# A change to a kernel

A Trainium2 kernel in raw Bass. Each change is traced through the code before it is run; then its result is given, and at the end why.

## The inputs

From the reference program:

~~~python
kernel_name = 'mk_early_fusion_d2_tok_img512_r4_1bf166'
~~~

The reference program's inputs, by name, type and shape:

~~~text
x: float32 [32, 3, 96, 96]
txt: float32 [32, 77, 128]
L0_tok_W_main: float32 [64, 768]
L0_tok_b_main: float32 [64]
L0_tok_W_sx: float32 [16, 768]
L0_tok_b_sx: float32 [16]
L0_tok_W_sy: float32 [16, 768]
L0_tok_b_sy: float32 [16]
L0_tok_ln_g: float32 [128]
L0_tok_ln_b: float32 [128]
L0_attn_qkv1_w: float32 [128, 384]
L0_attn_qkv2_w: float32 [128, 384]
L0_attn_proj_w: float32 [128, 128]
L0_attn_conv1_w: float32 [16, 6]
L0_attn_conv1_b: float32 [16]
L0_attn_conv2_w: float32 [4, 16]
L0_attn_conv2_b: float32 [4]
L0_attn_chain_logit: float32 []
L0_ffn_Wg: float32 [128, 8]
L0_ffn_W1: float32 [8, 128, 256]
L0_ffn_b1: float32 [8, 256]
L0_ffn_W2: float32 [8, 256, 128]
L0_ffn_b2: float32 [8, 128]
L1_attn_Wq: float32 [128, 128]
L1_attn_bq: float32 [128]
L1_attn_Wk: float32 [128, 128]
L1_attn_bk: float32 [128]
L1_attn_Wv: float32 [128, 128]
L1_attn_bv: float32 [128]
L1_attn_Wo: float32 [128, 128]
L1_attn_bo: float32 [128]
L1_attn_rel_k: float32 [137, 16]
L1_attn_rel_v: float32 [137, 16]
L1_ffn_router_w: float32 [128, 8]
L1_ffn_router_b: float32 [8]
L1_ffn_Wi: float32 [8, 128, 512]
L1_ffn_Wh: float32 [8, 128, 512]
L1_ffn_b: float32 [8, 512]
L1_ffn_Wo: float32 [8, 128, 128]
L1_ffn_bo: float32 [8, 128]
~~~

## The kernel

This version passes the check below. Parts that the changes do not touch are left out, as marked.

~~~python
from contextlib import ExitStack, contextmanager
import numpy as np
import concourse.bass as bass
from concourse import mybir
F32 = mybir.dt.float32
F16 = mybir.dt.float16
ALU = mybir.AluOpType
ACT = mybir.ActivationFunctionType
AX_X = mybir.AxisListType.X
B = 32
NT = 36
TX = 77
N = NT + TX
D = 128
H = 8
DK = D // H
LN_EPS = 1e-5
BANK = 512
HB = 4
class Steps:
    def __init__(self, engine, sem, loop=0, per=0):
        self.engine, self.sem, self.base, self.per, self.n = engine, sem, loop * per, per, 0
    def done(self, instruction):
        instruction.then_inc(self.sem, 1)
        self.n += 1
        self.engine.wait_ge(self.sem, self.base + self.n)
    def close(self):
        assert self.n == self.per, (self.n, self.per)
class Phase:
# ... lines 30 to 37 left out
    def sb(self, name, shape, dtype=F32):
        return self.ctx.enter_context(self.nc.sbuf_tensor(f"{self.name}_{name}", shape, dtype))
    def sem(self, name):
        self.sems.append(self.nc.alloc_semaphore(f"{self.name}_{name}"))
        return self.sems[-1]
    def block(self):
        return self.nc.Block()
# ... lines 45 to 65 left out
def tokenize(nc, h, ps, ident, eps, dram):
    CW = 14
    with Phase(nc, "tok") as ph:
# ... lines 69 to 72 left out
        bias = ph.sb("bias", [D, 1])
# ... lines 74 to 78 left out
        loads, txt_in, out_ready, tokT_ready, rows_ready = (ph.sem(s) for s in (
            "loads", "txt_in", "out_ready", "tokT_ready", "rows_ready"))
        var_ready, std_ready, stats_done, dve_step = (ph.sem(s) for s in (
            "var_ready", "std_ready", "stats_done", "dve_step"))
        weights_in = ph.sem("weights_in")
        IB = [11, 11, 10]
        with ph.block() as block:
            @block.sync
            def _(sp):
                sp.dma_start(wv[:], dram["tok_wv"]).then_inc(weights_in, 16)
                sp.dma_start(xv[:], dram["x_v"]).then_inc(loads, 16)
                sp.dma_start(wh[:], dram["tok_wh"]).then_inc(weights_in, 16)
                sp.dma_start(xh[:], dram["x_h"]).then_inc(loads, 16)
                sp.dma_start(bias[:], dram["tok_bias"]).then_inc(weights_in, 16)
                sp.dma_start(gain[:], dram["tok_gain"].partition_broadcast(NT)).then_inc(weights_in, 16)
                sp.dma_start(shift[:], dram["tok_shift"].partition_broadcast(NT)).then_inc(weights_in, 16)
                sp.dma_start(h[NT:N, :, :], dram["txt"].rearrange("b t d -> t b d")).then_inc(txt_in, 16)
                sp.wait_ge(txt_in, 16)
            @block.tensor
            def _(pe):
                pe.wait_ge(weights_in, 80)
                pe.wait_ge(loads, 32)
                b0 = 0
                for k, nb in enumerate(IB):
                    out = ps[:, k, 0:nb * NT]
                    for p in range(4):
                        for c in range(3):
                            pe.matmul(out, wv[:, p, c, :], xv[:, c, 6 * b0:6 * (b0 + nb), p:p + 11:2],
                                      start=(p == 0 and c == 0), stop=False)
                    for p in range(4):
                        for c in range(3):
                            last = pe.matmul(out, wh[:, p, c, :], xh[:, c, b0:b0 + nb, p:p + 11:2, :],
                                             start=False, stop=(p == 3 and c == 2))
                    last.then_inc(out_ready, 1)
                    b0 += nb
                pe.wait_ge(tokT_ready, 3)
                for b in range(B):
                    tr = pe.transpose(ps[0:NT, b // 4, (b % 4) * D:(b % 4 + 1) * D], tokT[:, b * NT:(b + 1) * NT], ident[:])
                    if b % 4 == 3:
                        tr.then_inc(rows_ready, 1)
            @block.scalar
            def _(act):
                b0 = 0
                for k, nb in enumerate(IB):
                    act.wait_ge(out_ready, k + 1)
                    act.activation(tokT[:, b0 * NT:(b0 + nb) * NT], ps[:, k, 0:nb * NT], ACT.Identity,
                                   bias=bias[:]).then_inc(tokT_ready, 1)
                    b0 += nb
                act.wait_ge(var_ready, 1)
                act.activation(t["std"][:], t["var"][:], ACT.Sqrt, bias=eps[0:NT]).then_inc(std_ready, 1)
            @block.vector
            def _(dve):
                steps = Steps(dve, dve_step)
                for k in range(8):
                    dve.wait_ge(rows_ready, k + 1)
                    steps.done(dve.tensor_copy(tok[:, 4 * k:4 * k + 4, :],
                                               ps[0:NT, k, :].rearrange("p (b d) -> p b d", d=D)))
                ln_statistics(dve, steps, tok, NT, t, var_ready, std_ready, stats_done)
                wide = [NT, B, D]
                steps.done(dve.tensor_tensor(tok[:], tok[:], t["mean"][:].unsqueeze(2).broadcast_to(wide), ALU.subtract))
# ... lines 139 to 147 stand in the diff
        with ph.block() as block:
            @block.vector
            def _(dve):
                steps = Steps(dve, dve_step)
                ln_statistics(dve, steps, h, N, t, var_ready, std_ready, stats_done)
                for b in range(B):
                    dve.tensor_scalar(hn[:, b, :], h[:, b, :], t["mean"][:, b:b + 1], t["rstd"][:, b:b + 1],
                                      ALU.subtract, ALU.mult).then_inc(rows_ready, 1)
            @block.tensor
            def _(pe):
                for b in range(B):
                    pe.wait_ge(rows_ready, b + 1)
                    tr = pe.transpose(ps[:, b // 4, (b % 4) * N:(b % 4 + 1) * N], hn[:, b, :], ident[0:N, 0:N])
                    if b % 4 == 3:
                        tr.then_inc(turned, 1)
            @block.scalar
            def _(act):
                act.wait_ge(var_ready, 1)
                act.activation(t["std"][:], t["var"][:], ACT.Sqrt, bias=eps[0:N]).then_inc(std_ready, 1)
                for k in range(B // 4):
                    act.wait_ge(turned, k + 1)
                    act.activation(hT[:, 4 * k:4 * k + 4, :], ps[:, k, 0:4 * N].rearrange("p (b n) -> p b n", n=N),
                                   ACT.Copy).then_inc(moved, 1)
                act.wait_ge(moved, B // 4)
def signal(engine, instruction, sem, count):
    instruction.then_inc(sem, 1)
    engine.wait_ge(sem, count)
def after(engine, sem, count):
    if count > 0:
        engine.wait_ge(sem, count)
def logic_attention(nc, h, hT, ps, ident, dram):
    W = H * N
    R, G, C = 16, 7, 6
    RING, SAVED = 8, 5
    UNITS, STEPS, PAIRS = 15, 8, 4
    HALF = HB * N
    CA, CB, GA, X, Y = 0, 2, 4, 6, 7
    SCORED = (1, 3, 4, 6)
    maps = nc.dram_tensor("la_maps", (SAVED, N, C, W), F32, kind="Internal").ap()
    with Phase(nc, "la") as ph:
        sb = ph.sb
# ... lines 189 to 193 left out
        b1, b2, w_chain = sb("b1", [128, 1]), sb("b2", [128, 1]), sb("w_chain", [N, 1])
        one, tiny = sb("one", [128, 1]), sb("tiny", [128, 1])
        w1, w2 = sb("w1", [128, 4, 16]), sb("w2", [128, 4, 4, 2])
        q, k = sb("q", [128, 2, 2 * N]), sb("k", [128, 2 * N])
        V1, V2 = sb("V1", [N, 5, D]), sb("V2", [N, D])
        P, PT = sb("P", [N, 2, 2, W]), sb("PT", [N, 2, W])
        S, ST = sb("S", [N, 4, 2, W]), sb("ST", [N, 2, W])
        Cr, Cl = sb("Cr", [N, 3, W]), sb("Cl", [N, W])
        pairs, left = sb("pairs", [128, RING, W]), sb("left", [32, 2, W])
        hid, opened = sb("hid", [128, 4, 2, HALF]), sb("opened", [128, 2, 2, HALF])
        gate = sb("gate", [N, 4, W])
# ... lines 205 to 207 left out
        top, total, inv = sb("top", [N, 2, H]), sb("total", [N, 2 * H]), sb("inv", [N, 2 * H])
# ... lines 209 to 214 left out
        s = {n: ph.sem(n) for n in names}
        ring = [ph.sem(f"ring{i}") for i in range(RING)]
        left_in = [ph.sem(f"left_in{i}") for i in range(2)]
        S_saved, ln_saved = ([ph.sem(f"{n}{i}") for i in range(2)] for n in ("S_saved", "ln_saved"))
        gates_in = [ph.sem(f"gates_in{i}") for i in range(2)]
# ... lines 220 to 230 left out
        def banks(bank, parts=N):
# ... lines 232 to 242 left out
        with ph.block() as block:
            @block.sync
            def _(sp):
                for tile, name in loads:
                    sp.dma_start(tile[:], dram[name]).then_inc(s["consts_in"], 16)
                sp.dma_start(w_chain[:], dram["la_chain"].partition_broadcast(N)).then_inc(s["consts_in"], 16)
# ... lines 249 to 309 left out
            def _(pool):
                pool.memset(pairs[:], 0.0).then_inc(s["zeroed"], 1)
                pool.memset(left[:], 0.0).then_inc(s["zeroed"], 1)
                for p in PERIODS:
                    m, c, f, z = p - 1, p, p + 2, p + 3
                    if ok(f):
                        pool.wait_ge(s["inv_ready"], f + 1)
                        for i in range(2):
                            x = by_head(P[:, f % 2, i])
                            pool.tensor_tensor(x, x, per_head(inv[:, i * H:(i + 1) * H]), ALU.mult).then_inc(s["P_ready"], 1)
                    if ok(c):
                        after(pool, s["soft_ready"], c)
                        pool.tensor_tensor(diff[:], S[:, c % 4, 1], S[:, c % 4, 0], ALU.subtract).then_inc(s["diff_ready"], 1)
                    if ok(m):
                        pool.wait_ge(s["mix_step"], 5 * m + 3)
                        pool.tensor_tensor(soft[:], soft[:], Cr[:, m % 3], ALU.add).then_inc(s["two_terms"], 1)
                    if ok(z):
                        for i in range(2):
                            pool.wait_ge(s["top_ready"], 2 * z + i + 1)
                            if i == 0:
                                after(pool, s["prod_made"], 2 * (z - 1))
                            pool.tensor_tensor(by_head(P[:, z % 2, i]), by_head(S[:, z % 4, i]), per_head(top[:, i]),
                                               ALU.subtract).then_inc(s["shifted"], 1)
                    if ok(m):
                        pool.wait_ge(s["E_inv"], m + 1)
                        x = by_head(mix[:, m % 2])
                        pool.tensor_tensor(x, x, per_head(mix_inv[:]), ALU.mult).then_inc(s["E_ready"], 1)
            @block.tensor
            def _(pe):
                def conv(c, g):
# ... lines 340 to 344 left out
                    for i in range(4 if g < G else 1):
# ... lines 346 to 351 left out
                        rows = slice(32 * i, 32 * i + 32)
# ... lines 353 to 550 left out
            def _(dve):
                def sums(f):
# ... lines 553 to 556 left out
                    dve.reciprocal(inv[:], total[:]).then_inc(s["inv_ready"], 1)
# ... lines 558 to 646 left out
                def add_output(e):
                    dve.wait_ge(s["out_made"], e + 1)
                    dve.tensor_tensor(h[:, e, :], ps[0:N, Y, 256:256 + D], h[:, e, :], ALU.add).then_inc(s["added"], 1)
# ... lines 650 to 653 left out
                dve.wait_ge(s["consts_in"], ALL_IN)
# ... lines 655 to 661 left out
                for p in PERIODS:
# ... lines 663 to 677 left out
                        straight_scores(z, 1)
                    if ok(c):
                        absolute(c)
                    if ok(f):
                        turned_softmax(f)
                        values(f)
                    if ok(m):
                        mix_total_of(m)
                    if ok(e):
                        turned_mix(e)
                    if ok(f):
                        transported(f)
                    if ok(e):
                        attended(e)
                    if ok(p + 4):
# ... lines 693 to 727 stand in the diff
                pe.wait_ge(s["gate_ready"], 1)
                for k in range(2):
# ... lines 730 to 781 stand in the diff
                dve.tensor_tensor(gate[:], scores, peak[:].unsqueeze(2).broadcast_to(wide), ALU.subtract).then_inc(s["shifted"], 1)
# ... lines 783 to 789 stand in the diff
                for k in range(2):
                    for r in range(TOP // 8):
                        steps.done(dve.max(best[:, k, r, :], left[:, k, :]))
                        steps.done(dve.match_replace(left[:, k, :], best[:, k, r, :], left[:, k, :], -1.0))
                    steps.done(dve.max(best[:, k, TOP // 8, :], left[:, k, :]))
                    last = best[:, k, TOP // 8, TOP % 8 - 1:TOP % 8]
                    steps.done(dve.tensor_scalar(above[:, k, :], rows[:, k, :], last, None, ALU.is_gt))
                    steps.done(dve.tensor_scalar(equal[:, k, :], rows[:, k, :], last, None, ALU.is_equal))
                    steps.done(dve.tensor_reduce(room[:, k:k + 1], above[:, k, :], AX_X, ALU.add))
                    steps.done(dve.tensor_scalar(room[:, k:k + 1], room[:, k:k + 1], -1.0, float(TOP), ALU.mult, ALU.add))
                    steps.done(dve.tensor_tensor_scan(rank[:, k, :], ones[:], equal[:, k, :], 0.0, ALU.mult, ALU.add))
# ... lines 801 to 822 stand in the diff
    SCALE_COLS = 2
    G4 = -(-N // 4)
    CHUNK = 8
    CHUNKS = -(-N // CHUNK)
    HALVES = ((0, 16), (16, G4))
    Q4 = 4
    with Phase(nc, "ra") as ph:
        sb = ph.sb
        weights = sb("weights", [N, H, B, N])
        q_room = sb("q_room", [128, 2 * B * N])
        k_room = sb("k_room", [128, 4 * G4 * B])
        V = sb("V", [N, B, D])
        w_q, w_k, w_v, w_out = (sb(n, [D, D]) for n in ("w_q", "w_k", "w_v", "w_out"))
        b_q, b_k, b_v, b_out = sb("b_q", [D, 1]), sb("b_k", [D, 1]), sb("b_v", [N, D]), sb("b_out", [N, D])
        rel_k, q_scale, q_bias = sb("rel_k", [D, J]), sb("q_scale", [D, 2]), sb("q_bias", [D, 2])
        half_mask = sb("half_mask", [D, 2])
        top, total, inv = sb("top", [N, 2, H]), sb("total", [N, 2, H]), sb("inv", [N, 2, H])
# ... lines 840 to 851 left out
        s = {n: ph.sem(n) for n in names}
        loads = [(w_q, "ra_w_q"), (w_k, "ra_w_k"), (w_v, "ra_w_v"), (w_out, "ra_w_out"), (b_q, "ra_b_q"), (b_k, "ra_b_k"),
                 (rel_k, "ra_rel_k"), (q_scale, "ra_q_scale"), (half_mask, "ra_half_mask")]
        rows = [(b_v, "ra_b_v"), (b_out, "ra_b_out")]
# ... lines 856 to 862 left out
        with ph.block() as block:
            @block.sync
            def _(sp):
                for tile, name in loads:
                    sp.dma_start(tile[:], dram[name]).then_inc(s["consts_in"], 16)
                for tile, name in rows:
                    sp.dma_start(tile[:], dram[name].partition_broadcast(N)).then_inc(s["consts_in"], 16)
                sp.wait_ge(s["scores_made"], B)
                for part in (slice(0, N - 1), slice(N - 1, N)):
                    sp.dma_start(rel_v[part], dram["ra_rel_v"][part]).then_inc(s["tables_in"], 16)
                sp.dma_start(pick, dram["ra_pick"]).then_inc(s["tables_in"], 16)
            @block.gpsimd
            def _(pool):
                pool.wait_ge(s["consts_in"], ALL_IN)
                pool.tensor_tensor(h[:], h[:], b_out[:].unsqueeze(1).broadcast_to([N, B, D]), ALU.add).then_inc(s["bias_added"], 1)
                for b in range(B):
                    pool.wait_ge(s["inv_ready"], b + 1)
                    zb = by_head(z[:, b % 4])
                    pool.tensor_tensor(zb, zb, inv[:, b % 2].unsqueeze(2).broadcast_to([N, H, N]), ALU.mult).then_inc(s["normed"], 1)
            @block.tensor
            def _(pe):
                def project(c):
# ... lines 885 to 887 left out
                    bank, images = 3 * (c % 2), hT[:, Q4 * c:Q4 * c + Q4, :].rearrange("p b n -> p (b n)")
                    pe.matmul(ps[:, bank, 0:Q4 * N], w_q[:], images, start=True, stop=True).then_inc(s["q_made"], 1)
                    pe.matmul(ps[:, bank + 1, 0:Q4 * N], w_k[:], images, start=True, stop=True)
                    for i in range(Q4):
                        mm = pe.matmul(ps[0:N, bank + 2, i * D:(i + 1) * D], hT[:, Q4 * c + i, :], w_v[:], start=True, stop=True)
                    mm.then_inc(s["kv_made"], 1)
                def far_scores(u):
# ... lines 895 to 897 left out
                    for i, at in enumerate(queries(u)):
                        for j in range(4):
                            rows4 = slice(32 * j, 32 * j + 32)
                            mm = pe.matmul(ps[0:N, 4 * (u % 2) + j, i * 64:(i + 1) * 64], rel_k[rows4, N - 1 - at:J - at],
                                           q[rows4, :, :, at], start=True, stop=True)
                    mm.then_inc(s["far_made"], 1)
                def scores(b):
                    if b >= 1:
                        pe.wait_ge(s["shifted"], b)
# ... lines 907 to 911 left out
                    for t in range(2):
                        for j in range(4):
                            mm = pe.matmul(ps[0:N, j, t * N:(t + 1) * N], weights[:, 2 * j + t, b, :], ident[0:N, 0:N],
                                           start=False, stop=True, skip_group_check=True)
                    mm.then_inc(s["scores_made"], 1)
                def turn(b):
                    pe.wait_ge(s["normed"], b + 1)
                    if b >= 2:
                        pe.wait_ge(s["weights_ready"], b - 1)
                    for hd in range(H):
                        tr = pe.transpose(ps[0:N, 4 + 2 * (b % 2) + hd // HB, hd % HB * N:(hd % HB + 1) * N],
                                          z[:, b % 4, hd * N:(hd + 1) * N], ident[0:N, 0:N])
                    tr.then_inc(s["turned"], 1)
                def far_values(v):
                    if v >= 4:
                        pe.wait_ge(s["y2_dve"] if v % 2 else s["y2_act"], (v - 4) // 2 + 1)
                    for g in range(2 * v, min(2 * v + 2, G4)):
                        for r in range(4):
                            at = 4 * g + r
                            if at < N:
                                mm = pe.matmul(ps[32 * r:32 * r + 32, v % 4, g % 2 * 256:(g % 2 + 1) * 256], rel_v[:, at * DK:at * DK + 32],
                                               weights[:].rearrange("k h b n -> k (h b) n")[:, :, at], start=True, stop=True)
                    mm.then_inc(s["y2_made"], 1)
                def place(c):
                    lo, hi = HALVES[c]
# ... lines 937 to 941 left out
                    for hd in range(H):
                        for r in range(4):
                            n = len(range(4 * lo + r, min(4 * hi, N), 4))
                            mm = pe.matmul(ps[:, 4 + r, 0:n * B], pick[32 * r:32 * r + DK, hd, :],
                                           y2[32 * r:32 * r + DK, 0:n, hd * B:(hd + 1) * B], start=(hd == 0), stop=(hd == H - 1))
                    mm.then_inc(s["pick_made"], 1)
                def near_values(c):
                    if c >= 2:
                        pe.wait_ge(s["yT_ready"], c - 1)
                    bank = 3 * (c % 2)
                    for i in range(Q4):
                        b = Q4 * c + i
                        for t in range(2):
                            for j in range(4):
                                mm = pe.matmul(ps[32 * j:32 * j + 32, bank + t, i * N:(i + 1) * N], V[:, b, 32 * j:32 * j + 32],
                                               weights[:, 2 * j + t, b, :], start=True, stop=True)
                    mm.then_inc(s["near_made"], 1)
                def outputs(c):
                    pe.wait_ge(s["yT_ready"], c + 1)
                    if c >= 2:
                        pe.wait_ge(s["added"], c - 1)
                    for i in range(Q4):
                        mm = pe.matmul(ps[0:N, 3 * (c % 2) + 2, i * D:(i + 1) * D], yT[:, c % 2, i * N:(i + 1) * N], w_out[:],
                                       start=True, stop=True)
                    mm.then_inc(s["out_made"], 1)
                pe.wait_ge(s["consts_in"], ALL_IN)
# ... lines 968 to 1000 left out
            def far_values_out(v):
                n = len(range(2 * v, min(2 * v + 2, G4)))
                lo = 2 * v % 16
                return y2[:, lo:lo + n, :], ps[:, v % 4, 0:n * 256].rearrange("p (g x) -> p g x", g=n)
            def placed(c, r):
                lo, hi = HALVES[c]
# ... lines 1007 to 1009 left out
            def _(act):
# ... lines 1011 to 1021 left out
                for b in range(B + 2):
# ... lines 1023 to 1025 left out
                    if b >= 2:
                        act.wait_ge(s["turned"], b - 1)
                        bank = 4 + 2 * (b % 2)
# ... lines 1029 to 1071 left out
                def add(c):
                    dve.wait_ge(s["out_made"], c + 1)
                    part = h[:, Q4 * c:Q4 * c + Q4, :]
                    dve.tensor_tensor(part, ps[0:N, 3 * (c % 2) + 2, :].rearrange("p (b d) -> p b d", d=D), part,
                                      ALU.add).then_inc(s["added"], 1)
# ... lines 1077 to 1110 left out
def lstm_experts(nc, h, hT, ps, ident, eps, dram, out):
    E, K, T = 8, 2, B
    C = K * N
    P = E // 2
# ... lines 1115 to 1119 left out
    with Phase(nc, "ls") as ph:
        sb = ph.sb
# ... lines 1122 to 1125 left out
            def _(sp):
                sp.dma_start(w_in[:], dram["ls_w_in"]).then_inc(w_in_loaded, 16)
                sp.dma_start(w_rec[:], dram["ls_w_rec"]).then_inc(w_rec_loaded, 16)
# ... lines 1129 to 1135 left out
        bias = sb("bias", [D, E, 4])
# ... lines 1137 to 1154 left out
        wide = [N, T, E]
        with ph.block() as block:
# ... lines 1157 to 1162 left out
                    sp.dma_start(tile[:], dram[name]).then_inc(s["consts_in"], 16)
# ... lines 1164 to 1201 left out
            def _(pe):
# ... lines 1203 to 1213 left out
                for i, m in enumerate((mask, wmask)):
                    pe.wait_ge(s["masks_ready"], i + 1)
                    for k in range(4):
                        tr = pe.transpose(ps[:, i, k * N:(k + 1) * N], m[:, 8 * k:8 * k + 8].rearrange("p t e k -> p (t e k)"),
# ... lines 1218 to 1221 left out
                for t in range(T):
                    for e in range(E):
# ... lines 1224 to 1228 left out
                        for j in range(4):
                            out_j = ps[:, n % 3 * 2 + j // 2, j % 2 * 256:j % 2 * 256 + C]
                            for w, x in PASSES:
                                mm = pe.matmul(out_j, w_in_parts[:, w, e, j, :], xm[:, t % 2, e, :, x, 0:N],
                                               start=((w, x) == PASSES[0]), stop=(t == 0 and (w, x) == PASSES[-1]))
                            if t:
# ... lines 1235 to 1238 left out
                                for w, x in PASSES:
                                    mm = pe.matmul(out_j, w_rec_parts[:, w, e, j, :], state_parts[:, x, e], start=False,
# ... lines 1241 to 1249 left out
            def _(act):
                def turn(i, dst):
                    act.wait_ge(s["turned_made"], i + 1)
                    act.activation(dst, ps[:, i, 0:4 * N].rearrange("p (k n) -> p k n", k=4), ACT.Copy).then_inc(s["turned_ready"], 1)
                def gate(n, j):
# ... lines 1255 to 1263 left out
                def high_part(q):
                    act.wait_ge(s["state_ready"], q + 1)
                    act.activation(state_parts[:, 0, q % P * 2:q % P * 2 + 2].rearrange("p e c -> p (e c)"), state[:],
                                   ACT.Copy).then_inc(s["high_ready"], 1)
                by_part = hT_parts[:].rearrange("p t i n -> p i t n")
                act.activation(by_part[:, 0, :, 0:N], hT[:], ACT.Copy).then_inc(s["hT_high"], 1)
                act.wait_ge(w_in_loaded, 16)
                act.activation(w_in_parts[:, 0], w_in[:], ACT.Copy).then_inc(s["w_in_high"], 1)
                act.wait_ge(w_rec_loaded, 16)
                act.activation(w_rec_parts[:, 0], w_rec[:], ACT.Copy).then_inc(s["w_rec_high"], 1)
# ... lines 1274 to 1278 left out
                act.wait_ge(s["consts_in"], 48)
# ... lines 1280 to 1297 left out
            def _(dve):
                steps = Steps(dve, s["dve_step"])
# ... lines 1300 to 1355 left out
                for k in range(K):
                    chosen = mask[:, :, :, k]
# ... lines 1358 to 1403 left out
def build(nc, dram, out):
    with ExitStack() as ctx:
        def sb(name, shape):
            return ctx.enter_context(nc.sbuf_tensor(name, shape, F32))
        h = sb("h", [N, B, D])
        hT = sb("hT", [D, B, N])
        ident = sb("ident", [128, 128])
        eps = sb("eps", [128, 1])
        ps = ctx.enter_context(nc.psum_tensor("ps", [128, 8, BANK], F32))
        const_in = ctx.enter_context(nc.semaphore("const_in"))
        eps_set = ctx.enter_context(nc.semaphore("eps_set"))
        with nc.Block() as block:
            @block.sync
            def _(sp):
                sp.dma_start(ident[:], dram["ident"]).then_inc(const_in, 16)
                sp.wait_ge(const_in, 16)
            @block.vector
            def _(dve):
                dve.memset(eps[:], LN_EPS).then_inc(eps_set, 1)
                dve.wait_ge(eps_set, 1)
# ... lines 1424 to 1431 stand in the diff
def host_layout(a):
    P = {}
    x = a["x"]
    cells = x.reshape(B, 3, 6, 2, 8, 12, 8)
    v = cells.transpose(3, 4, 6, 1, 0, 2, 5).reshape(128, 3, B * 6, 12)
    P["x_v"] = np.pad(v, ((0, 0), (0, 0), (0, 0), (1, 1)))
    cells = x.reshape(B, 3, 12, 8, 6, 2, 8)
    v = cells.transpose(5, 3, 6, 1, 0, 2, 4).reshape(128, 3, B, 12, 6)
    P["x_h"] = np.pad(v, ((0, 0), (0, 0), (0, 0), (1, 1), (0, 0)))
    wm = a["L0_tok_W_main"].reshape(64, 3, 2, 8, 2, 8)
    wx = a["L0_tok_W_sx"].reshape(16, 3, 2, 8, 2, 8)
    wy = a["L0_tok_W_sy"].reshape(16, 3, 2, 8, 2, 8)
    wv = np.zeros((128, 4, 3, D), np.float32)
    wh = np.zeros((128, 4, 3, D), np.float32)
# ... lines 1446 to 1463 left out
    P["la_w_v"] = np.concatenate([v1, v2], axis=1)
    P["la_w_out"] = a["L0_attn_proj_w"]
    row = np.arange(128)
    which = row % 32 // DK
    P["la_which"] = np.stack([which == i for i in range(2)], 1) * np.float32(DK ** -0.5)
    r4, c8 = row % 32 // 8, row % 8
    P["la_key_hot"] = (r4[:, None] == np.arange(4)).astype(np.float32)
    P["la_w1_rows"] = np.where(c8[:, None] < 6, a["L0_attn_conv1_w"].T[c8 % 6], 0).astype(np.float32)
    P["la_g_hot"] = (row[:, None] // 16 == np.arange(8).reshape(2, 4).T.reshape(-1)).astype(np.float32)
    P["la_w2_rows"] = a["L0_attn_conv2_w"].T[row % 16]
    P["la_b1"] = a["L0_attn_conv1_b"][row % 16].reshape(128, 1)
    P["la_b2"] = a["L0_attn_conv2_b"][row // 2 % 4].reshape(128, 1)
    P["la_chain"] = a["L0_attn_chain_logit"].reshape(1)
    P["ec_w_gate"] = a["L0_ffn_Wg"]
# ... lines 1478 to 1486 stand in the diff
    P["ra_b_v"], P["ra_b_out"] = a["L1_attn_bv"], a["L1_attn_bo"]
    far = a["L1_attn_rel_k"].shape[0] // 2
    place = np.clip(np.arange(2 * N - 1) - (N - 1), -far, far) + far
    P["ra_rel_k"] = np.tile(a["L1_attn_rel_k"][place].T, (H, 1))
    k = np.arange(N)
    P["ra_rel_v"] = np.zeros((N, N + 1, DK), np.float32)
    P["ra_rel_v"][:, :N] = a["L1_attn_rel_v"][np.clip(k[:, None] - k[None, :], -far, far) + far]
    P["ra_rel_v"] = P["ra_rel_v"].reshape(N, (N + 1) * DK)
    odd = np.arange(D) // DK % 2
    P["ra_half_mask"] = np.stack([odd == 0, odd == 1], 1).astype(np.float32)
    P["ra_q_scale"] = P["ra_half_mask"] * np.float32(D ** -0.5)
    pick = np.zeros((4, 32, H, D), np.float32)
    for hd in range(H):
        pick[:, np.arange(DK), hd, hd * DK + np.arange(DK)] = 1.0
# ... lines 1501 to 1503 left out
    gate = [0, 1, 3, 2]
# ... lines 1505 to 1510 left out
def kernel(**inputs):
# ... lines 1512 to 1515 left out
    dram = {k: nc.dram_tensor("in_" + k, v.shape, F32, kind="ExternalInput").ap() for k, v in arrays.items()}
# ... lines 1517 to 1520 left out
~~~

## The check

Each version is built for the chip and then run in the instruction-level simulator with its race detector on. The run must end, and the outputs must be finite and agree with the reference within bounds. A version can fail by a data race, a semaphore race, a deadlock, NaN or inf, wrong values, a read of memory that it has not written, or a refusal by the build. The simulator fills memory that was never written with NaN and refuses most reads of bytes that still belong to an earlier tile.

## Change 1, to the kernel above

~~~diff
--- before.py
+++ after.py
@@ -139,9 +139,10 @@
                 steps.done(dve.tensor_tensor(tok[:], tok[:], t["rstd"][:].unsqueeze(2).broadcast_to(wide), ALU.mult))
                 steps.done(dve.tensor_tensor(tok[:], tok[:], gain[:].unsqueeze(1).broadcast_to(wide), ALU.mult))
                 steps.done(dve.tensor_tensor(h[0:NT, :, :], tok[:], shift[:].unsqueeze(1).broadcast_to(wide), ALU.add))
-def norm_and_turn(nc, name, h, hT, ps, ident, eps):
+def norm_and_turn(nc, name, h, hT, ps, ident, eps, hn=None):
     with Phase(nc, name) as ph:
-        hn = ph.sb("hn", [N, B, D])
+        if hn is None:
+            hn = ph.sb("hn", [N, B, D])
         t = mean_and_rstd(ph, "ln", N)
         var_ready, std_ready, stats_done, dve_step, rows_ready, turned, moved = (ph.sem(s) for s in (
             "var_ready", "std_ready", "stats_done", "dve_step", "rows_ready", "turned", "moved"))
@@ -693,35 +694,92 @@
                         projected(p + 4)
                     if ok(e):
                         add_output(e)
-def expert_choice(nc, h, hT, ps, ident, dram):
-    E, F, TOP = 8, 256, 2 * N // 8
-    HALF = B // 2
-    Q = 4
+def expert_choice(nc, h, hT, ps, ident, eps, dram):
+    E, F, TOP, PLACES = 8, 256, 2 * N // 8, 32
+    HALF, Q = B // 2, 4
+    GROUPS = HALF // Q
     with Phase(nc, "ec") as ph:
         sb = ph.sb
+        hn = sb("hn", [N, B, D])
         w_gate = sb("w_gate", [D, E])
         w1, b1 = sb("w1", [D, E, F]), sb("b1", [128, E, 2])
-        w2 = sb("w2", [128, E, 2, D])
-        b2 = sb("b2", [128, HALF, D])
-        gate = sb("gate", [N, B, E])
+        w2, b2 = sb("w2", [128, E, 2, D]), sb("b2", [128, E, D])
+        place_no = sb("place_no", [N, PLACES])
+        consts_in = ph.sem("consts_in")
+        with ph.block() as block:
+            @block.sync
+            def _(sp):
+                sp.dma_start(w_gate[:], dram["ec_w_gate"]).then_inc(consts_in, 16)
+                sp.dma_start(place_no[:], dram["ec_place_no"].partition_broadcast(N)).then_inc(consts_in, 16)
+                sp.dma_start(b1[:], dram["ec_b1"]).then_inc(consts_in, 16)
+                sp.dma_start(w1[:], dram["ec_w1"]).then_inc(consts_in, 16)
+                sp.dma_start(w2[:], dram["ec_w2"]).then_inc(consts_in, 16)
+                sp.dma_start(b2[:].rearrange("p e d -> p (e d)"), dram["ec_b2"].partition_broadcast(128)).then_inc(consts_in, 16)
+        norm_and_turn(nc, "ec_norm", h, hT, ps, ident, eps, hn)
+        gate, place = sb("gate", [N, B, E]), sb("place", [N, B, E])
         peak, total, inv = sb("peak", [N, B]), sb("total", [N, B]), sb("inv", [N, B])
         rows = sb("rows", [128, 2, N])
         left, best = sb("left", [128, 2, N]), sb("best", [128, 2, 4, 8])
         above, equal, rank = sb("above", [128, 2, N]), sb("equal", [128, 2, N]), sb("rank", [128, 2, N])
         room, ones = sb("room", [128, 2]), sb("ones", [128, N])
-        hid = sb("hid", [128, 2, 2, Q * N])
-        names = ("consts_in scores_made shifted raised gate_ready rows_made rows_ready chosen turned_back "
-                 "bias_made hid_made hid_ready out_made added dve_step").split()
+        hot, weighted = sb("hot", [N, 2, E, Q, PLACES]), sb("weighted", [N, 2, E, Q, PLACES])
+        chosen_x = sb("chosen_x", [D, 2, E, HALF, PLACES])
+        back = sb("back", [128, 2 * GROUPS, E, N])
+        hid = sb("hid", [128, 2, 2, HALF, PLACES])
+        result = sb("result", [128, 2 * GROUPS, E, D])
+        names = ("scores_made shifted raised gate_ready rows_made chosen turned_back place_ready hot_ready weighted_ready "
+                 "gathered chosen_x_ready turned back_ready hid_zero hid_made hid_ready out_made out_ready put_back added dve_step").split()
         s = {n: ph.sem(n) for n in names}
         wide = [N, B, E]
+        def images(q):
+            return slice(Q * q, Q * q + Q)
         with ph.block() as block:
-            @block.sync
-            def _(sp):
-                for tile, name in ((w_gate, "ec_w_gate"), (w1, "ec_w1"), (b1, "ec_b1"), (w2, "ec_w2"), (b2, "ec_b2")):
-                    sp.dma_start(tile[:], dram[name]).then_inc(s["consts_in"], 16)
             @block.tensor
             def _(pe):
-                pe.wait_ge(s["consts_in"], 80)
+                def gather(q):
+                    pe.wait_ge(s["hot_ready"], q + 1)
+                    after(pe, s["chosen_x_ready"], q)
+                    for i in range(Q):
+                        mm = pe.matmul(ps[:, i // 2, i % 2 * 256:(i % 2 + 1) * 256], hn[:, Q * q + i, :], hot[:, q % 2, :, i, :],
+                                       start=True, stop=True)
+                    mm.then_inc(s["gathered"], 1)
+                def turn(q):
+                    pe.wait_ge(s["weighted_ready"], q + 1)
+                    after(pe, s["back_ready"], q)
+                    for e in range(E):
+                        tr = pe.transpose(ps[:, 2 + e // HB, e % HB * N:(e % HB + 1) * N],
+                                          weighted[:, q % 2, e].rearrange("p i s -> p (i s)"), ident[0:N, 0:N])
+                    tr.then_inc(s["turned"], 1)
+                def first(n):
+                    k, e = n // E, n % E
+                    if e == 0:
+                        pe.wait_ge(s["chosen_x_ready"], GROUPS * (k + 1))
+                    for c in range(2):
+                        after(pe, s["hid_ready"], 2 * n - 1 + c)
+                        pe.matmul(ps[:, 4 + c, 0:HALF * TOP], w1[:, e, c * 128:(c + 1) * 128], chosen_x[:, k, e, :, 0:TOP],
+                                  start=True, stop=True).then_inc(s["hid_made"], 1)
+                def second(n):
+                    pe.wait_ge(s["hid_ready"], 2 * n + 2)
+                    after(pe, s["out_ready"], n - 1)
+                    for g in range(GROUPS):
+                        for c in range(2):
+                            mm = pe.matmul(ps[:, 6 + n % 2, g * D:(g + 1) * D], hid[:, n % 2, c, images(g)].rearrange("p i s -> p (i s)"),
+                                           w2[:, n % E, c, :], start=(c == 0), stop=(c == 1))
+                    mm.then_inc(s["out_made"], 1)
+                def put_back(q):
+                    k = q // GROUPS
+                    bank = 4 if q in (5, 7) else 0
+                    pe.wait_ge(s["out_ready"], E * (k + 1))
+                    pe.wait_ge(s["back_ready"], 2 * GROUPS)
+                    pe.wait_ge(s["chosen_x_ready"], 2 * GROUPS)
+                    after(pe, s["added"], q if q < 5 else q - 1)
+                    for e in range(E):
+                        for i in range(Q):
+                            rows_of = slice(32 * i, 32 * i + 32)
+                            mm = pe.matmul(ps[0:N, bank + i, 0:D], back[rows_of, q, e, :], result[rows_of, q, e, :],
+                                           start=(e == 0), stop=(e == E - 1))
+                    mm.then_inc(s["put_back"], 1)
+                pe.wait_ge(consts_in, 96)
                 for b in range(B):
                     mm = pe.matmul(ps[0:N, 0, b * E:(b + 1) * E], hT[:, b, :], w_gate[:], start=True, stop=True)
                 mm.then_inc(s["scores_made"], 1)
@@ -730,52 +788,76 @@
                     tr = pe.transpose(ps[:, 1, k * N:(k + 1) * N], gate[:, k * HALF:(k + 1) * HALF, :].rearrange("p b e -> p (b e)"),
                                       ident[0:N, 0:N])
                 tr.then_inc(s["rows_made"], 1)
-                pe.wait_ge(s["chosen"], 1)
                 for k in range(2):
-                    tr = pe.transpose(ps[0:N, 0, k * 128:(k + 1) * 128], rows[:, k, :], ident[:])
-                tr.then_inc(s["turned_back"], 1)
-                for j in range(8):
-                    lo = j % 4 * Q
-                    if j >= 4:
-                        pe.wait_ge(s["added"], j - 3)
-                    pe.matmul(ps[0:N, 1 + j % 4, :], rows[:, j // 4, :], b2[:, lo:lo + Q, :].rearrange("p b d -> p (b d)"),
-                              start=True, stop=True).then_inc(s["bias_made"], 1)
-                pe.wait_ge(s["added"], 8)
-                with pe.Fori(0, B // Q) as g:
-                    def second(e):
-                        pe.wait_ge(s["hid_ready"], 2 * E * g + 2 * e + 2)
-                        pe.wait_ge(s["added"], 8 + E * g + e - 1)
-                        for i in range(Q):
-                            for c in range(2):
-                                mm = pe.matmul(ps[0:N, 6 + e % 2, i * D:(i + 1) * D], hid[:, e % 2, c, i * N:(i + 1) * N],
-                                               w2[:, e, c, :], start=(c == 0), stop=(c == 1))
-                        mm.then_inc(s["out_made"], 1)
-                    for e in range(E):
-                        for c in range(2):
-                            if e >= 2:
-                                pe.wait_ge(s["hid_ready"], 2 * E * g + 2 * e + c - 3)
-                            pe.matmul(ps[:, 2 + (2 * e + c) % 4, 0:Q * N], w1[:, e, c * 128:(c + 1) * 128],
-                                      hT[:, bass.ds(g * Q, Q), :].rearrange("p b n -> p (b n)"),
-                                      start=True, stop=True).then_inc(s["hid_made"], 1)
-                        if e:
-                            second(e - 1)
-                    second(E - 1)
+                    pe.wait_ge(s["chosen"], k + 1)
+                    pe.transpose(ps[0:N, 6 + k, 0:128], rank[:, k, :], ident[:]).then_inc(s["turned_back"], 1)
+                pe.wait_ge(s["place_ready"], 2)
+                for q in range(GROUPS):
+                    gather(q)
+                    turn(q)
+                for n in range(2 * E):
+                    first(n)
+                    if n:
+                        second(n - 1)
+                    if n % 2 and n < E:
+                        gather(GROUPS + n // 2)
+                        turn(GROUPS + n // 2)
+                    if n % 2 and n > E:
+                        put_back((n - E) // 2)
+                second(2 * E - 1)
+                for q in range(GROUPS, 2 * GROUPS):
+                    put_back(q)
             @block.scalar
             def _(act):
+                def take_chosen(q):
+                    act.wait_ge(s["gathered"], q + 1)
+                    act.activation(chosen_x[:, q // GROUPS, :, images(q % GROUPS), :].rearrange("p e i s -> p i e s"),
+                                   ps[:, 0:2, :].rearrange("p k (i e s) -> p (k i) e s", e=E, s=PLACES), ACT.Copy)\
+                       .then_inc(s["chosen_x_ready"], 1)
+                def raise_hidden(n):
+                    for c in range(2):
+                        act.wait_ge(s["hid_made"], 2 * n + c + 1)
+                        after(act, s["out_made"], n - 1)
+                        act.activation(hid[:, n % 2, c, :, 0:TOP], ps[:, 4 + c, 0:HALF * TOP].rearrange("p (i s) -> p i s", s=TOP),
+                                       ACT.Gelu, bias=b1[:, n % E, c:c + 1]).then_inc(s["hid_ready"], 1)
                 act.wait_ge(s["shifted"], 1)
                 act.activation(gate[:], gate[:], ACT.Exp).then_inc(s["raised"], 1)
-                with act.Fori(0, B // Q) as g:
-                    for e in range(E):
-                        for c in range(2):
-                            act.wait_ge(s["hid_made"], 2 * E * g + 2 * e + c + 1)
-                            if e >= 2:
-                                act.wait_ge(s["out_made"], E * g + e - 1)
-                            act.activation(hid[:, e % 2, c, :], ps[:, 2 + (2 * e + c) % 4, 0:Q * N], ACT.Gelu,
-                                           bias=b1[:, e, c:c + 1]).then_inc(s["hid_ready"], 1)
+                for q in range(GROUPS):
+                    take_chosen(q)
+                act.wait_ge(s["hid_zero"], 1)
+                for n in range(2 * E):
+                    raise_hidden(n)
+                    if n % 2 and n < E:
+                        take_chosen(GROUPS + n // 2)
             @block.vector
             def _(dve):
                 steps = Steps(dve, s["dve_step"])
+                def one_hot(q):
+                    after(dve, s["gathered"], q - 1)
+                    after(dve, s["weighted_ready"], q - 1)
+                    shape = [N, E, Q, PLACES]
+                    x = hot[:, q % 2]
+                    signal(dve, dve.tensor_tensor(x, place[:, images(q), :].rearrange("p i e -> p e i").unsqueeze(3).broadcast_to(shape),
+                                                  place_no[:].unsqueeze(1).unsqueeze(1).broadcast_to(shape), ALU.is_equal),
+                           s["hot_ready"], q + 1)
+                    after(dve, s["turned"], q - 1)
+                    dve.tensor_tensor(weighted[:, q % 2], x, gate[:, images(q), :].rearrange("p i e -> p e i").unsqueeze(3).broadcast_to(shape),
+                                      ALU.mult).then_inc(s["weighted_ready"], 1)
+                def take_back(q):
+                    dve.wait_ge(s["turned"], q + 1)
+                    dve.tensor_copy(back[:, q].rearrange("p (k e) n -> p k (e n)", k=2), ps[:, 2:4, 0:HB * N]).then_inc(s["back_ready"], 1)
+                def take_result(n):
+                    k, e = n // E, n % E
+                    dve.wait_ge(s["out_made"], n + 1)
+                    dve.tensor_tensor(result[:, GROUPS * k:GROUPS * (k + 1), e, :], ps[:, 6 + n % 2, :].rearrange("p (g d) -> p g d", d=D),
+                                      b2[:, e, :].unsqueeze(1).broadcast_to([128, GROUPS, D]), ALU.add).then_inc(s["out_ready"], 1)
+                def add(q):
+                    bank = 4 if q in (5, 7) else 0
+                    dve.wait_ge(s["put_back"], q + 1)
+                    part = h[:, images(q), :]
+                    dve.tensor_tensor(part, ps[0:N, bank:bank + Q, 0:D], part, ALU.add).then_inc(s["added"], 1)
                 steps.done(dve.memset(ones[:], 1.0))
+                dve.memset(hid[:], 0.0).then_inc(s["hid_zero"], 1)
                 dve.wait_ge(s["scores_made"], 1)
                 scores = ps[0:N, 0, 0:B * E].rearrange("p (b e) -> p b e", e=E)
                 steps.done(dve.tensor_reduce(peak[:], scores, AX_X, ALU.max))
@@ -783,7 +865,7 @@
                 dve.wait_ge(s["raised"], 1)
                 steps.done(dve.tensor_reduce(total[:], gate[:], AX_X, ALU.add))
                 steps.done(dve.reciprocal(inv[:], total[:]))
-                dve.tensor_tensor(gate[:], gate[:], inv[:].unsqueeze(2).broadcast_to(wide), ALU.mult).then_inc(s["gate_ready"], 1)
+                signal(dve, dve.tensor_tensor(gate[:], gate[:], inv[:].unsqueeze(2).broadcast_to(wide), ALU.mult), s["gate_ready"], 1)
                 dve.wait_ge(s["rows_made"], 1)
                 steps.done(dve.tensor_copy(rows[:], ps[:, 1, 0:2 * N].rearrange("p (k n) -> p k n", k=2)))
                 steps.done(dve.tensor_copy(left[:], rows[:]))
@@ -801,22 +883,28 @@
                     steps.done(dve.scalar_tensor_tensor(equal[:, k, :], rank[:, k, :], room[:, k:k + 1], equal[:, k, :],
                                                         ALU.is_le, ALU.mult))
                     steps.done(dve.tensor_tensor(above[:, k, :], above[:, k, :], equal[:, k, :], ALU.add))
-                dve.tensor_tensor(rows[:], rows[:], above[:], ALU.mult).then_inc(s["chosen"], 1)
-                dve.wait_ge(s["turned_back"], 1)
-                steps.done(dve.tensor_copy(gate[:], ps[0:N, 0, 0:B * E].rearrange("p (b e) -> p b e", e=E)))
-                for j in range(8):
-                    dve.wait_ge(s["bias_made"], j + 1)
-                    part = h[:, Q * j:Q * j + Q, :]
-                    signal(dve, dve.tensor_tensor(part, ps[0:N, 1 + j % 4, :].rearrange("p (b d) -> p b d", d=D), part,
-                                                  ALU.add), s["added"], j + 1)
-                with dve.Fori(0, B // Q) as g:
-                    for e in range(E):
-                        dve.wait_ge(s["out_made"], E * g + e + 1)
-                        for i in range(Q):
-                            row = h[:, g * Q + i, :]
-                            one = dve.scalar_tensor_tensor(row, ps[0:N, 6 + e % 2, i * D:(i + 1) * D], gate[:, g * Q + i, e:e + 1],
-                                                           row, ALU.mult, ALU.add)
-                        signal(dve, one, s["added"], 8 + E * g + e + 1)
+                    steps.done(dve.tensor_tensor_scan(rank[:, k, :], ones[:], above[:, k, :], 0.0, ALU.mult, ALU.add))
+                    dve.tensor_tensor(rank[:, k, :], rank[:, k, :], above[:, k, :], ALU.mult).then_inc(s["chosen"], 1)
+                for k in range(2):
+                    dve.wait_ge(s["turned_back"], k + 1)
+                    signal(dve, dve.tensor_copy(place[:, k * HALF:(k + 1) * HALF, :],
+                                                ps[0:N, 6 + k, 0:128].rearrange("p (b e) -> p b e", e=E)), s["place_ready"], k + 1)
+                one_hot(0)
+                for q in range(GROUPS):
+                    one_hot(q + 1)
+                    take_back(q)
+                for n in range(E):
+                    take_result(n)
+                    if n % 2 == 0:
+                        take_back(GROUPS + n // 2)
+                        if n < E - 2:
+                            one_hot(GROUPS + n // 2 + 1)
+                for n in range(E, 2 * E):
+                    take_result(n)
+                    if n % 2 == 0:
+                        add((n - E) // 2)
+                for q in range(GROUPS, 2 * GROUPS):
+                    add(q)
 def relative_attention(nc, h, hT, ps, ident, dram):
     J = 2 * N - 1
     W = H * N
@@ -1424,8 +1512,7 @@
         tokenize(nc, h, ps, ident, eps, dram)
         norm_and_turn(nc, "la_norm", h, hT, ps, ident, eps)
         logic_attention(nc, h, hT, ps, ident, dram)
-        norm_and_turn(nc, "ec_norm", h, hT, ps, ident, eps)
-        expert_choice(nc, h, hT, ps, ident, dram)
+        expert_choice(nc, h, hT, ps, ident, eps, dram)
         norm_and_turn(nc, "ra_norm", h, hT, ps, ident, eps)
         relative_attention(nc, h, hT, ps, ident, dram)
         lstm_experts(nc, h, hT, ps, ident, eps, dram, out)
@@ -1478,9 +1565,8 @@
     P["ec_w1"] = a["L0_ffn_W1"].transpose(1, 0, 2)
     P["ec_b1"] = a["L0_ffn_b1"].reshape(8, 2, 128).transpose(2, 0, 1)
     P["ec_w2"] = a["L0_ffn_W2"].reshape(8, 2, 128, D).transpose(2, 0, 1, 3)
-    b2 = np.zeros((16, 8, 16, D), np.float32)
-    b2[np.arange(16), :, np.arange(16), :] = a["L0_ffn_b2"]
-    P["ec_b2"] = b2.reshape(128, 16, D)
+    P["ec_b2"] = a["L0_ffn_b2"].reshape(8 * D)
+    P["ec_place_no"] = np.arange(1, 33).astype(np.float32)
     for n, w in (("q", "Wq"), ("k", "Wk"), ("v", "Wv"), ("out", "Wo")):
         P["ra_w_" + n] = a["L1_attn_" + w]
     P["ra_b_q"], P["ra_b_k"] = a["L1_attn_bq"].reshape(D, 1), a["L1_attn_bk"].reshape(D, 1)
~~~

### Trace

1. The diff, hunk by hunk.
- `norm_and_turn` takes an optional `hn`.
- The head of `expert_choice`: new `hn`, `b2`, `place_no`, and a load block on `consts_in`; the norm is called inside; new `hot`, `weighted`, `chosen_x`, `back`, `result`, `place`, `hid`.
- PE: gather, turn, first, second, put_back over banks 0-7, and `rank` turned into banks 6 and 7.
- ACT: `take_chosen`, `raise_hidden`.
- DVE: `one_hot`, `take_back`, `take_result`, `add`, a second scan into `rank`, and `gate_ready` signalled with a wait.
- `build` drops the separate norm call; `host_layout` gives `ec_b2` as 1024 values and `ec_place_no` as 1..32.

2. Constants: TOP = 226//8 = 28, PLACES 32, HALF 16, GROUPS 4, N 113. Space per partition:
- globals: 16384+14464+516 = 31364
- first allocations: 16384+32+8192+64+8192+4096+128 = 37088
- small ones: about 7700
- `hot`+`weighted` 16384, `chosen_x` 32768, `back` 28928, `hid` 8192, `result` 32768

The total is about 195 KB, against roughly 208 KiB (212,992 B) usable by the Trainium skill's SBUF page. More than 5 KiB is spare.

3. Loads. Six DMAs add 16 each, and `pe.wait_ge(consts_in, 96)` is the full sum, so no partial count can pass. Do DVE and ACT read constants without a wait? DVE reads `place_no` after `turned_back`, ACT reads `b1` after `hid_made`, and DVE reads `b2` after `out_made`. All three come from PE after the 96. The `b2` target is [128, 1024] and `partition_broadcast(128)` has that shape. The ec_norm phase lies inside and owns its own semaphores; what its exit clears is in left-out lines.

4. Ranks. `above` holds exactly 28 ones per row. The second scan gives running counts, and multiplying by `above` leaves 1..28 at chosen tokens and 0 elsewhere. Each scan goes through `steps.done`. The product increments `chosen`, and PE waits `k + 1` before transposing `rank[:, k, :]` into [113, 128] of bank 6+k. DVE meanwhile works on the other k. The copy splits 128 as (b e), the order of the forward transpose. `place_no` starts at 1, so unchosen tokens match nothing, and columns 28-31 are all zero.

5. Operand shapes. In `one_hot`, the place view has free steps (1, 8, 0), `place_no` (0, 0, 1), and the output is contiguous: three free dims each. Gather's moving operand is 8x32 = 256 columns in half a bank. `take_chosen` merges (k i) with steps 512 and 256, which is regular. `first` is 16x28 = 448 columns. `second` has 128 stationary columns (i s) and writes g*128 of one bank; each g finishes its c pair before the next start clears bits, so no partial sum is lost.

6. Is any place of `hid` unwritten? ACT writes `0:TOP`, while `second` reads all 32. `dve.memset(hid[:], 0.0)` with `hid_zero`, which ACT awaits, supplies the rest. `chosen_x`, `weighted`, `back` and `result` are written whole. For places 28-31, `result` is b2 and `back` is zero, so they add nothing.

7. Early loop by hand. DVE runs one_hot(0), one_hot(1), take_back(0), ... one_hot(4), take_back(3). one_hot(2) waits gathered 1, weighted_ready 1 and turned 1: exactly the readers of slot 0. PE gather(1) waits chosen_x_ready 1, and turn(1) waits back_ready 1. one_hot(4) needs gathered 3 and turned 3, both reached before take_back(3). No cycle. Banks 0, 1, 6 and 7 had older contents; `place_ready` 2 comes after DVE read all of them.

8. Middle loop.
- n=0: first(0) waits chosen_x_ready 4.
- n=1: first(1) waits hid_ready 1 and 2, second(0) waits hid_ready 2, then gather(4) and turn(4) need hot_ready and weighted_ready 5 from one_hot(4).
- ACT does raise 0, raise 1, take_chosen(4).
- DVE does take_result(0), take_back(4), one_hot(5), the last needing gathered 4 and turned 4.
- n=3: gather(5) needs chosen_x_ready 5, available after ACT's raise 1.
- n=7: group 7, with one_hot(7) made at DVE n=4.

raise_hidden(2) waits out_made 1, the reader of slot 0. second(2) waits out_ready 1, the reader of bank 6. Each count names the right predecessor.

9. Second half. put_back(0) comes at n=9 and waits out_ready 8, back_ready 8 and chosen_x_ready 8, so banks 0-3 are free. DVE does take_result(8), then add(0), which needs put_back(0); second(8) was issued before it. n=11: second(10) needs out_ready 9, put_back(1) needs added 1; both come from steps DVE has passed. n=15: put_back(3) needs added 3, made after take_result(12). Then second(15) needs out_ready 14; DVE performs add(3) after take_result(14), and its put_back(3) is already issued. put_back(4) waits out_ready 16. No cycle.

10. Are banks 4-7 safe for q=5 and q=7? q=5 waits added 4. ACT's last reads of banks 4 and 5 ended at hid_ready 32, awaited in second(15), and DVE's reads of 6 and 7 ended at out_ready 16. q=6 reuses 0-3 after q=4 and needs added 5, which is `q - 1`. q=7 reuses 4-7 after q=5 and needs added 6, again `q - 1`. add(4) reads 0-3 while q=5 writes 4-7, so no bank is shared.

11. Row tiles. put_back's four 32-row tiles may run together, and the Trainium skill's PSUM page says two row tiles writing one bank collide. The output is `ps[0:N, bank + i, 0:D]`, a bank for each tile, with one accumulation group in each. The operands share partitions `32 * i`.

12. The tail. add(6) and add(7) increment `added`, but nobody waits for 7 or 8, while the old code waited inside `signal`. The next phase reads `h` on DVE, and the Trainium skill's Vector page says a same-engine read after write is not safe by itself. Does the end of the block cover it? The all-engine barrier is described as drain plus wait; whether this block's end uses it is not printed here. The passing `add_output(e)` also ends DVE's program without a wait, which is only a hint, since other engines' waits there are left out. This remains the one open risk.

13. Values: out = sum of gate*(gelu(x w1 + b1) w2 + b2) over chosen tokens, the same sum as before; `hn` is the normalised input that `hT` transposes.

14. Weighing: every slot and bank count traced agrees, no deadlock appears, and space fits. The riskiest access among the printed waits is put_back's reuse of banks 4-7, closed by `pe.wait_ge(s["out_ready"], E * (k + 1))` and second(15)'s wait on hid_ready 32. The remaining doubt is the unwaited final adds, which a draining block end would order. The forecast is a pass.

Verdict before the run: it passes the check (chance of passing: 83 in 100).

### Result

The version passed the check. It also gave the right result on a Trainium2 chip.

## Why change 1 passed

A near version failed with a data race:

~~~text
PsumBankConflict: PSUM bank conflict (core 0): PE WRITE(ps) and the earlier DVE READ(ps) both use PSUM bank 7, partitions 0-31, and nothing orders them: the earlier instruction is DVE instruction #1237 and engine PE is only synchronized with DVE instructions through #1236.
Prior Instruction I-16794 : DVE TensorCopy wait:S[ec_turned_back]>=1 out=[dt.float32@ec_place_set:[[256, 113], [1, 128]]] in=[dt.float32@ps_set+3584:[[4096, 113], [1, 128]]]  update:S[ec_place_ready]++1
[cut]
~~~

From that version to this one:

~~~diff
--- before.py
+++ after.py
@@ -791,5 +791,5 @@
                 for k in range(2):
                     pe.wait_ge(s["chosen"], k + 1)
-                    pe.transpose(ps[0:N, 7, k * 128:(k + 1) * 128], rank[:, k, :], ident[:]).then_inc(s["turned_back"], 1)
+                    pe.transpose(ps[0:N, 6 + k, 0:128], rank[:, k, :], ident[:]).then_inc(s["turned_back"], 1)
                 pe.wait_ge(s["place_ready"], 2)
                 for q in range(GROUPS):
@@ -889,5 +889,5 @@
                     dve.wait_ge(s["turned_back"], k + 1)
                     signal(dve, dve.tensor_copy(place[:, k * HALF:(k + 1) * HALF, :],
-                                                ps[0:N, 7, k * 128:(k + 1) * 128].rearrange("p (b e) -> p b e", e=E)), s["place_ready"], k + 1)
+                                                ps[0:N, 6 + k, 0:128].rearrange("p (b e) -> p b e", e=E)), s["place_ready"], k + 1)
                 one_hot(0)
                 for q in range(GROUPS):
~~~

The easiest place to break is the turning back of `rank`. PE loops over k with only `pe.wait_ge(s["chosen"], k + 1)`. DVE increments `chosen` to 2 before its first copy out of PSUM, so nothing makes the second transpose wait for the copy of the first.

The line that keeps it right is `pe.transpose(ps[0:N, 6 + k, 0:128], ...)`: k=0 goes to bank 6 and k=1 to bank 7. While DVE copies bank 6, PE writes bank 7. The later `pe.wait_ge(s["place_ready"], 2)` orders all subsequent PE writes to both banks after both copies.

The near version put both halves in bank 7, at columns `k * 128`. Its message names the DVE TensorCopy with `wait:S[ec_turned_back]>=1`, reading `ps_set+3584`, which is 7 x 512, the start of bank 7: the copy of k=0. The PE write is cut from the message; by the printed code it is the transpose of k=1, because the copy itself waits for the transpose of k=0 and every later PE write to bank 7 follows `pe.wait_ge(s["place_ready"], 2)`. Disjoint columns do not help: by the Trainium skill's PSUM page, a TensorE write and a VectorE read of one bank and quadrant collide whatever the address. That page and the message agree, and the rule decides the case.

Elsewhere the counts hold, for example `after(pe, s["added"], q if q < 5 else q - 1)` before banks 0-3 and 4-7 are reused.

The trace in hindsight. The forecast was right. The bank and slot counts of steps 7 to 10 decided it and recount correctly. Step 4 is the gap: it places the transposes in "bank 6+k" with DVE at work on the other k, but never asks whether the second transpose can meet the first copy, the very place where the near version failed. Step 7 covers only later writes, through `place_ready` 2. Step 12 rested on lines left out and on a guess about the block's end; the simulator run reported no race there, and the result on the chip was right, though neither shows the mechanism. Step 3 likewise left the norm phase's exit to unprinted lines.

To carry over. When a loop on TensorE writes PSUM pieces that VectorE copies out one by one, and its waits track only the inputs, check that each piece has its own bank, or at least its own quadrant of it; disjoint columns of one bank and quadrant still collide.
